# A change to a kernel

A Trainium2 kernel in Tile for eight cores. Each change is traced through the code before it is run; then its result is given, and at the end why.

## The inputs

From the reference program:

~~~python
kernel_name = 'mk_vit_tower_d1_tok_img256_r4_f80869'
~~~

The reference program's inputs, by name, type and shape, before any split over the cores:

~~~text
x: bfloat16 [16, 1, 224, 224]
L0_tok_W: bfloat16 [64, 64]
L0_tok_b: bfloat16 [64]
L0_attn_W_ih: bfloat16 [64, 64]
L0_attn_W_hh: bfloat16 [64, 64]
L0_attn_b_ih: bfloat16 [64]
L0_attn_b_hh: bfloat16 [64]
L0_ffn_gate_w: bfloat16 [64, 16]
L0_ffn_gate_b: bfloat16 [16]
L0_ffn_w1: bfloat16 [16, 64, 128]
L0_ffn_b1: bfloat16 [16, 128]
L0_ffn_w2: bfloat16 [16, 128, 64]
L0_ffn_b2: bfloat16 [16, 64]
L0_ffn_gamma: bfloat16 [64]
L0_ffn_beta: bfloat16 [64]
~~~

## The kernel

This version passes the check below.

~~~python
from contextlib import ExitStack
import ml_dtypes
import numpy as np
import concourse.bass as bass
from concourse import mybir
F32 = mybir.dt.float32
BF16 = mybir.dt.bfloat16
F16 = mybir.dt.float16
ACTF = mybir.ActivationFunctionType
ALU = mybir.AluOpType
PSUM = bass.MemoryType.PSUM
T, E = 16, 16
CH = [(0, 4), (4, 4), (8, 4), (12, 4)]
EPS = 1e-5
def input_shard_spec():
    return {"x": (None, None, ("core_a", "core_b"), "hbm")}
def _constants():
    q = np.zeros((64, 64), np.float64)
    for m in range(63):
        q[m, : m + 1] = 1.0
        q[m, m + 1] = -(m + 1)
        q[m] /= np.sqrt((m + 1) * (m + 2))
    qt = q.T
    c = np.zeros((128, 6, 128), np.float64)
    c[:64, 0, :64] = qt
    c[:64, 0, 64:] = qt
    c[64, 0, 63] = 1.0
    c[64, 0, 127] = 1.0
    c[:, 1, :] = np.eye(128)
    for j in range(2):
        s = slice(64 * j, 64 * j + 64)
        c[64 * j : 64 * j + 63, 2, j] = 1.0 / 64
        c[64 * j : 64 * j + 64, 2, 2 + j] = 1.0 / 64
        c[s, 3, s] = qt
        c[s, 4, s] = q
        c[s, 5, :64] = np.eye(64)
        c[s, 5, 64:] = np.eye(64)
    return c.reshape(128, 768).astype(np.float16)
def _selectors():
    c = np.zeros((68, 17, 128), np.float16)
    for j in range(2):
        for e in range(17):
            c[17 * j + e, e, 64 * j : 64 * j + 63] = 1.0
            c[34 + 17 * j + e, e, 64 * j + 63] = 1.0
    return c.reshape(68, 17 * 128)
def kernel(tc, ins, outs):
    with tc.manual_schedule():
        _body(tc, ins, outs)
def _body(tc, ins, outs):
    nc = tc.nc
    out = outs[0]
    PE, ACT, DVE, POOL, SP = nc.tensor, nc.scalar, nc.vector, nc.gpsimd, nc.sync
    cdram = nc.inline_tensor(_constants(), name="kconst")
    sdram = nc.inline_tensor(_selectors(), name="ksel")
    idram = nc.inline_tensor(np.eye(128).astype(ml_dtypes.bfloat16), name="kident")
    plan = []
    def at(t, fn, *a, **k):
        plan.append((t, len(plan), lambda: fn(*a, **k)))
    def run():
        for _, _, fn in sorted(plan, key=lambda p: p[:2]):
            fn()
    with ExitStack() as ctx:
        pool = ctx.enter_context(tc.tile_pool(name="sb", bufs=1))
        wk = ctx.enter_context(tc.tile_pool(name="wk", bufs=2))
        ps = ctx.enter_context(tc.tile_pool(name="ps", bufs=1, space=PSUM))
        dp = ctx.enter_context(tc.tile_pool(name="dp", bufs=1, space=bass.MemoryType.DRAM))
        def sb(shape, dt, name):
            return pool.tile(shape, dt, name=name)
        def bank(name, tag, shape=(128, 512), dt=F32):
            return ps.tile(list(shape), dt, name=name, tag=tag, bufs=4 if tag == "z" else 1)
        def mm(o, lhsT, rhs, start, stop):
            PE.matmul(o, lhsT=lhsT, rhs=rhs, start=start, stop=stop, skip_group_check=True)
        def mm1(o, lhsT, rhs):
            PE.matmul(o, lhsT=lhsT, rhs=rhs, start=True, stop=True)
        xin = sb([112, 8, 112], BF16, "xin")
        identb = sb([128, 128], BF16, "identb")
        cstA = sb([128, 3, 128], F16, "cstA")
        cstB = sb([128, 3, 128], F16, "cstB")
        sel = sb([68, 17, 128], F16, "sel")
        W = sb([64, 2, 64], BF16, "W")
        Wih = sb([64, 64], BF16, "Wih")
        Whh = sb([64, 2, 64], BF16, "Whh")
        bcol = sb([65, 1], BF16, "bcol")
        bhc = sb([128, 1], BF16, "bhc")
        boc = sb([128, 1], BF16, "boc")
        gamb = sb([128, 1], BF16, "gamb")
        w1r = sb([65, 16, 128], BF16, "w1r")
        gwr = sb([64, 16], BF16, "gwr")
        gbr = sb([98, 16], BF16, "gbr")
        w2r = sb([128, 16, 64], BF16, "w2r")
        b2r = sb([128, 2, 64], BF16, "b2r")
        def two(name):
            return ins[name][:, :].unsqueeze(1).broadcast_to([64, 2, 64])
        def col(name):
            return ins[name][:].unsqueeze(1)
        dum = sb([1, 2], F32, "dum")
        nhalf = sb([98, 4], F32, "nhalf")
        WqB = sb([128, 128], F16, "WqB")
        WTB = sb([128, 128], BF16, "WTB")
        WhhB = sb([128, 128], BF16, "WhhB")
        WihB = sb([128, 128], F16, "WihB")
        gqB = sb([128, 32], F16, "gqB")
        GG = [sb([98, 2, 128], F16, f"GG{k}") for k in range(2)]
        c3 = cdram[:, :].rearrange("p (s c) -> p s c", s=6)
        SP.dma_start(out=xin[:], in_=ins["x"][:, 0].rearrange("t (i p) w -> (t i) p w", p=8))
        ACT.dma_start(out=cstA[:], in_=c3[:, 0:3])
        DVE.memset(dum[:, 0:1], 0.0)
        ACT.activation(out=dum[:, 1:2], in_=dum[:, 0:1], func=ACTF.Tanh)
        SP.dma_start(out=W[:], in_=two("L0_tok_W"))
        for t_ in (WqB, WihB, WhhB, WTB, gqB, b2r):
            DVE.memset(t_[:], 0.0)
        DVE.memset(bcol[64:65, :], 1.0)
        POOL.dma_start(out=bcol[0:64, :], in_=col("L0_tok_b"))
        SP.dma_start(out=Wih[:], in_=ins["L0_attn_W_ih"][:, :])
        SP.dma_start(out=Whh[:], in_=two("L0_attn_W_hh"))
        POOL.dma_start(out=bhc[0:64, :], in_=col("L0_attn_b_ih"))
        POOL.dma_start(out=bhc[64:128, :], in_=col("L0_attn_b_hh"))
        SP.dma_start(out=cstB[:], in_=c3[:, 3:6])
        SP.dma_start(out=w2r[:], in_=ins["L0_ffn_w2"].rearrange("e f h -> f e h"))
        SP.dma_start(out=w1r[0:64], in_=ins["L0_ffn_w1"].rearrange("e h f -> h e f"))
        SP.dma_start(out=w1r[64:65], in_=ins["L0_ffn_b1"][:, :].unsqueeze(0))
        SP.dma_start(out=gwr[:], in_=ins["L0_ffn_gate_w"][:, :])
        SP.dma_start(out=gbr[:], in_=ins["L0_ffn_gate_b"][:].unsqueeze(0).broadcast_to([98, 16]))
        SP.dma_start(out=sel[:], in_=sdram[:, :].rearrange("p (s c) -> p s c", s=17))
        SP.dma_start(out=b2r[34:50, 0, :], in_=ins["L0_ffn_b2"][:, :])
        SP.dma_start(out=b2r[51:67, 1, :], in_=ins["L0_ffn_b2"][:, :])
        for j in (0, 64):
            SP.dma_start(out=gamb[j : j + 64, :], in_=col("L0_ffn_gamma"))
        SP.dma_start(out=boc[0:64, :], in_=col("L0_ffn_beta"))
        SP.dma_start(out=boc[64:128, :], in_=col("L0_tok_b"))
        SP.dma_start(out=identb[:], in_=idram[:, :])
        POOL.memset(nhalf[:], -0.5)
        for k in range(2):
            POOL.memset(GG[k][:], 0.0)
            POOL.memset(GG[k][:, :, 50:51], 1.0)
            POOL.memset(GG[k][:, :, 67:68], 1.0)
        C1, IDH = cstA[:, 0, :], cstA[:, 1, :]
        V12, V3 = cstA[:, 2, 0:2], cstA[:, 2, 2:4]
        QTB, QB, DUP = cstB[:, 0, :], cstB[:, 1, :], cstB[:, 2, :]
        Wd = W[:].rearrange("d a k -> d (a k)")
        Whd = Whh[:].rearrange("d a k -> d (a k)")
        def blk(dst, src, w=64, e1=DVE.tensor_copy, e2=DVE.tensor_copy):
            e1(out=dst[0:64, 0:w], in_=src[0:64])
            e2(out=dst[64:128, w : 2 * w], in_=src[64:128])
        xp = sb([112, 7, 2, 8, 8], BF16, "xp")
        xT = sb([128, T, 7, 7], BF16, "xT")
        ihT = sb([64, 64], BF16, "ihT")
        S = {}
        def xp_copy(a, cp):
            cp(
                out=xp[:, :, a],
                in_=xin[:].rearrange("n p (j a q) -> n j a p q", a=2, q=8)[:, :, a],
            )
        def wq():
            S["wq"] = bank("wq", "y0")
            mm1(S["wq"][:, 0:64], Wd, C1[0:64, 0:64])
            blk(WqB, S["wq"][:, 0:64])
        def transposes(h):
            j0, j1 = ((0, 4), (4, 7))[h]
            S["xt", h] = bank(f"xt{h}", "z", (128, 4, 112))
            for j in range(j0, j1):
                mm1(
                    S["xt", h][:, j - j0, :], xp[:, j].rearrange("n a p q -> n (a p q)"),
                    IDH[0:112, 0:112],
                )
        def xT_copy(h, t0, t1, cp):
            j0, j1 = ((0, 4), (4, 7))[h]
            src = S["xt", h][:, 0 : j1 - j0, 7 * t0 : 7 * t1]
            cp(
                out=xT[:, t0:t1, :, j0:j1].rearrange("k t i j -> k (t i) j"),
                in_=src.rearrange("k j n -> k n j"),
            )
        def wih_a():
            S["wi"] = bank("wi", "y1")
            mm1(S["wi"][0:64, 0:64], Wih[:], IDH[0:64, 0:64])
            ACT.copy(out=ihT[:], in_=S["wi"][0:64, 0:64])
        def wih_b():
            S["wh"] = bank("wh", "y0")
            mm1(S["wh"][:, 0:64], C1[0:64, :], ihT[:])
            mm1(S["wh"][:, 64:128], Whd, IDH[0:64, 0:64])
            blk(WihB, S["wh"][:, 0:64])
            blk(WhhB, S["wh"][:, 64:128])
        def xTs(t0, n):
            return xT[:, t0 : t0 + n].rearrange("k t i j -> k (t i j)")
        at(2.8, wq)
        at(2.81, xp_copy, 0, DVE.tensor_copy)
        at(2.82, xp_copy, 1, ACT.copy)
        at(3.2, transposes, 0)
        at(3.5, transposes, 1)
        at(3.6, xT_copy, 0, 0, 4, DVE.tensor_copy)
        at(3.7, xT_copy, 1, 0, 4, ACT.copy)
        at(4.2, xT_copy, 0, 4, 16, DVE.tensor_copy)
        at(4.3, xT_copy, 1, 4, 16, ACT.copy)
        at(4.5, wih_a)
        at(5.0, wih_b)
        def var_mm(sq, var_w, v_ps, n):
            for k in range(n):
                mm1(v_ps[:, 2 * k : 2 * k + 2], sq[:, 98 * k : 98 * k + 98], var_w)
        def eps_add(v_ps, n, name):
            vs = wk.tile([98, 2 * n], F32, name=f"vs{name}", tag=f"vs{n}")
            DVE.tensor_scalar(out=vs[:], in0=v_ps, scalar1=EPS, scalar2=None, op0=ALU.add)
            return vs
        def rsqrt(vs, n, name, dt):
            rs = wk.tile([98, 2 * n], dt, name=f"rs{name}", tag=f"rs{n}{dt}")
            POOL.tensor_tensor(out=rs[:], in0=vs[:], in1=nhalf[:, 0 : 2 * n], op=ALU.pow)
            return rs
        def spread(rs, b_ps, n):
            for k in range(n):
                for j in range(2):
                    mm1(
                        b_ps[64 * j : 64 * j + 64, 98 * k : 98 * k + 98],
                        rs[:, 2 * k + j : 2 * k + j + 1].broadcast_to([98, 64]), IDH[0:98, 0:98],
                    )
        u1 = [sb([128, 196], F16, f"u1_{g}") for g in range(4)]
        def bias_q(o, n):
            return (o, C1[0:65, :], bcol[:].broadcast_to([65, n]))
        def ln1(g, t):
            def h_mm():
                S["h", g] = bank(f"h{g}", "z", (128, 196))
                mm(*bias_q(S["h", g][:], 196), True, False)
                mm(S["h", g][:], WqB[:], xTs(4 * g, 4), False, True)
            def square():
                S["sq", g] = wk.tile([128, 196], BF16, name=f"sqa{g}", tag="sq")
                ACT.activation(out=S["sq", g][:], in_=S["h", g][:], func=ACTF.Square)
            def v1_copy():
                S["v1", g] = wk.tile([128, 196], F32, name=f"v1_{g}", tag=f"v1_{g}", bufs=1)
                DVE.tensor_copy(out=S["v1", g][:], in_=S["h", g][:])
            def var():
                S["vb", g] = bank(f"vb{g}", "m")
                var_mm(S["sq", g], V12, S["vb", g][0:98, 0:4], 2)
            def eps():
                S["vs", g] = eps_add(S["vb", g][0:98, 0:4], 2, f"a{g}")
            def pw():
                S["rs", g] = rsqrt(S["vs", g], 2, f"a{g}", F16)
            def spr():
                S["sp", g] = bank(f"sp{g}", "z", (128, 196))
                spread(S["rs", g], S["sp", g], 2)
            def mul():
                DVE.tensor_tensor(out=u1[g][:], in0=S["v1", g][:], in1=S["sp", g][:], op=ALU.mult)
            def x_part():
                if g % 2 == 0:
                    S["rnn", g // 2] = bank(f"rnn{g // 2}", "r", (128, 8, 49))
                    mm(
                        S["rnn", g // 2][:].rearrange("k t n -> k (t n)"), DUP,
                        bhc[:].broadcast_to([128, 392]), True, False,
                    )
                dst = S["rnn", g // 2][:, 4 * (g % 2) : 4 * (g % 2) + 4].rearrange("k t n -> k (t n)")
                mm(dst, WihB[:], u1[g][:], False, False)
            at(t, h_mm)
            at(t + 0.35, square)
            at(t + 0.4, v1_copy)
            at(t + 0.7, var)
            at(t + 0.95, eps)
            at(t + 1.15, pw)
            at(t + 2.3, spr)
            at(t + 2.65, mul)
            return x_part
        T_LN = 4.1
        T_R = 7.3
        SR = 0.52
        xpart = [ln1(g, T_LN + 1.05 * g) for g in range(4)]
        for g in range(4):
            at(max(T_LN + 1.05 * g + 3.05, T_R + 8 * SR * (g // 2) - 0.25), xpart[g])
        R = [sb([128, n, 49], F16, f"R{c}") for c, (t0, n) in enumerate(CH)]
        where = [(c, t - t0) for c, (t0, n) in enumerate(CH) for t in range(t0, t0 + n)]
        def rnn_step(t):
            dst = S["rnn", t // 8][:, t % 8, :]
            if t:
                c, tl = where[t - 1]
                mm(dst, WhhB[:], R[c][:, tl, :], False, True)
            c, tl = where[t]
            ACT.activation(out=R[c][:, tl, :], in_=dst, func=ACTF.Tanh)
        for t in range(T):
            at(T_R + SR * t, rnn_step, t)
        w1q = sb([128, 16, 128], F16, "w1q")
        gbf = sb([98, 4, 16], F32, "gbf")
        w2c = sb([128, 16, 64], BF16, "w2c")
        b2c = sb([128, 2, 64], F32, "b2c")
        b2h = sb([128, 128], F16, "b2h")
        gamf = sb([128, 1], F32, "gamf")
        def w1_prep(k):
            p_ = bank(f"w1p{k}", "z")
            mm1(p_[:], C1[0:65, :], w1r[:, 4 * k : 4 * k + 4, :].rearrange("h e f -> h (e f)"))
            DVE.tensor_scalar(
                out=w1q[:, 4 * k : 4 * k + 4, :].rearrange("h e f -> h (e f)"), in0=p_[:],
                scalar1=0.5, scalar2=None, op0=ALU.mult,
            )
        def gq_prep():
            p_ = bank("gqp", "y1")
            mm1(p_[:, 0:16], C1[0:64, :], gwr[:])
            blk(gqB, p_[:, 0:16], 16)
            POOL.tensor_copy(out=gbf[:], in_=gbr[:].unsqueeze(1).broadcast_to([98, 4, 16]))
        def center(dst, src, n, name):
            s_ = sb([128, n], F32, f"cs{name}")
            DVE.reduce_sum(out=s_[:], in_=src, axis=mybir.AxisListType.X)
            POOL.tensor_scalar(out=s_[:], in0=s_[:], scalar1=1.0 / 64, scalar2=None, op0=ALU.mult)
            POOL.tensor_tensor(
                out=dst, in0=src, in1=s_[:].unsqueeze(2).broadcast_to([128, n, 64]), op=ALU.subtract
            )
        def w2_prep():
            center(w2c[:], w2r[:], 16, "w2")
        def b2_prep():
            center(b2c[:], b2r[:], 2, "b2")
            POOL.tensor_scalar(
                out=b2h[:], in0=b2c[:].rearrange("k a h -> k (a h)"), scalar1=0.5, scalar2=None,
                op0=ALU.mult,
            )
            POOL.tensor_copy(out=gamf[:], in_=gamb[:])
        def wt_prep():
            p_ = bank("wtp", "y0")
            mm1(p_[:, 0:64], Wd, IDH[0:64, 0:64])
            blk(WTB, p_[:, 0:64])
        at(T_R + 0.3, gq_prep)
        for k in range(4):
            at(T_R + 0.5 + 0.7 * k, w1_prep, k)
        at(T_R + 3.4, w2_prep)
        at(T_R + 6.0, b2_prep)
        at(T_R + 5.0, wt_prep)
        v16 = [sb([128, 49 * n], F16, f"v16_{c}") for c, (t0, n) in enumerate(CH)]
        gT = [sb([128, 49 * n], F16, f"gT{c}") for c, (t0, n) in enumerate(CH)]
        gB, gdr = {}, {}
        for c, (t0, n) in enumerate(CH):
            if c:
                gB[c] = sb([128, 17, 49 * n], F16, f"gB{c}")
                gdr[c] = dp.tile([68, 49 * n], F16, name=f"gdr{c}")
        def gate(c, t):
            t0, n = CH[c]
            cw, nk = 49 * n, n // 2
            G = 2 * nk
            L = {}
            gg = GG[c % 2]
            sc = gg[:, 0:nk, 0:34].rearrange("n k (a e) -> n k a e", a=2)
            gp = gg[:, 0:nk, 34:68].rearrange("n k (a e) -> n k a e", a=2)
            def q_mm():
                L["q"] = bank(f"q{c}", "y1" if c == 1 else "m")
                L["qp"], L["vp"] = L["q"][:, 0:cw], L["q"][0:98, 200 : 200 + G]
                mm(*bias_q(L["qp"], cw), True, False)
                mm(L["qp"], WqB[:], xTs(t0, n), False, False)
                mm(L["qp"], QTB, R[c][:].rearrange("k t n -> k (t n)"), False, True)
            def v_copy():
                DVE.tensor_copy(out=v16[c][:], in_=L["qp"])
            def square():
                L["sq"] = wk.tile([128, cw], BF16, name=f"sqb{c}", tag="sqb")
                DVE.tensor_tensor(out=L["sq"][:], in0=v16[c][:], in1=v16[c][:], op=ALU.mult)
            def var():
                for k in range(nk):
                    mm1(
                        L["q"][0:98, 256 + 32 * k : 288 + 32 * k], v16[c][:, 98 * k : 98 * k + 98],
                        gqB[:],
                    )
                var_mm(L["sq"], V12, L["vp"], nk)
            def eps():
                L["vs"] = eps_add(L["vp"], nk, f"b{c}")
            def pw():
                L["rs"] = rsqrt(L["vs"], nk, f"b{c}", F32)
                L["rs4"] = L["rs"][:].rearrange("n (k a) -> n k a", k=nk)
            def rs_col():
                POOL.tensor_copy(out=sc[:, :, :, 16], in_=L["rs4"])
            def scale():
                L["lr"] = wk.tile([98, G, 16], F32, name=f"lr{c}", tag="lr")
                DVE.tensor_tensor(
                    out=L["lr"][:],
                    in0=L["q"][0:98, 256 : 256 + 16 * G].rearrange("n (g e) -> n g e", g=G),
                    in1=L["rs"][:].unsqueeze(2).broadcast_to([98, G, 16]), op=ALU.mult,
                )
            def bias():
                L["lg"] = wk.tile([98, G, 16], F32, name=f"lg{c}", tag="lg")
                DVE.tensor_tensor(out=L["lg"][:], in0=L["lr"][:], in1=gbf[:, 0:G], op=ALU.add)
            def top():
                L["mx"] = wk.tile([98, G, 8], F32, name=f"mx{c}", tag="mx")
                for k in range(G):
                    DVE.max(out=L["mx"][:, k, :], in_=L["lg"][:, k, :])
            def mean():
                L["sm"] = wk.tile([98, G], F32, name=f"sm{c}", tag="sm")
                DVE.tensor_tensor(
                    out=L["sm"][:], in0=L["mx"][:, :, 0], in1=L["mx"][:, :, 1], op=ALU.add
                )
            def mask():
                L["mk"] = wk.tile([98, G, 16], F32, name=f"mk{c}", tag="mk")
                DVE.tensor_tensor(
                    out=L["mk"][:], in0=L["lg"][:],
                    in1=L["mx"][:, :, 1:2].broadcast_to([98, G, 16]), op=ALU.is_ge,
                )
            def diff():
                L["dl"] = wk.tile([98, G, 16], F32, name=f"dl{c}", tag="dl")
                DVE.scalar_tensor_tensor(
                    out=L["dl"][:], in0=L["sm"][:].unsqueeze(2).broadcast_to([98, G, 16]),
                    scalar=-0.5, in1=L["lg"][:], op0=ALU.mult, op1=ALU.add,
                )
            def tanh():
                L["th"] = wk.tile([98, G, 16], F32, name=f"th{c}", tag="th")
                ACT.activation(out=L["th"][:], in_=L["dl"][:], func=ACTF.Tanh)
            def plain():
                for a in range(2):
                    DVE.scalar_tensor_tensor(
                        out=gp[:, :, a, 0:16],
                        in0=L["th"][:].rearrange("n (k a) e -> n k a e", a=2)[:, :, a, :],
                        scalar=1.0, in1=L["mk"][:].rearrange("n (k a) e -> n k a e", a=2)[:, :, a, :],
                        op0=ALU.add, op1=ALU.mult,
                    )
            def scaled():
                DVE.tensor_tensor(
                    out=sc[:, :, :, 0:16], in0=gp[:, :, :, 0:16],
                    in1=L["rs4"].unsqueeze(3).broadcast_to([98, nk, 2, 16]), op=ALU.mult,
                )
            def trans():
                L["t"] = bank(f"t{c}", "m", (128, cw))
                for k in range(nk):
                    mm1(L["t"][:, 98 * k : 98 * k + 98], gg[:, k, :], IDH[0:98, 0:98])
            def g_copy():
                ACT.copy(out=gT[c][:], in_=L["t"][:])
            def put():
                SP.dma_start(out=gdr[c][:], in_=gT[c][0:68, :])
            def get(j):
                for r0, r1, d0, d1 in ((17 * j, 17 * j + 17, 0, 63), (34 + 17 * j, 51 + 17 * j, 63, 64)):
                    SP.dma_start(
                        out=gB[c][64 * j + d0 : 64 * j + d1].rearrange("p e n -> p (e n)"),
                        in_=gdr[c][r0:r1, :].rearrange("e n -> (e n)").unsqueeze(0)
                        .broadcast_to([d1 - d0, 17 * cw]),
                    )
            for dt, fn in (
                (0.27, q_mm), (0.65, v_copy), (1.0, square), (1.25, var), (1.45, eps), (1.65, pw),
                (2.8, rs_col), (2.75, scale), (3.0, bias), (3.2, top), (3.6, mean), (3.7, mask),
                (3.85, diff), (4.05, tanh), (4.35, plain), (4.65, scaled), (4.9, trans), (5.25, g_copy),
            ):
                at(t + dt, fn)
            if c:
                at(t + 5.6, put)
                at(t + 7.6, get, 0)
                at(t + 7.65, get, 1)
        def moe(c, t, P, tx):
            t0, n = CH[c]
            cw = 49 * n
            ge = 392 // cw
            NG = 16 // ge
            L = {}
            def xs_alloc():
                L["xs"] = wk.tile([128, 17, cw], F16, name=f"xs{c}", tag=f"xs{n}")
            def xs_psum(e0, ne):
                b_ = bank(f"gb{c}_{e0}", "z", (128, ge, cw))
                for e in range(ne):
                    mm1(b_[:, e], sel[:, e0 + e, :], gT[c][0:68, :])
                DVE.tensor_tensor(
                    out=L["xs"][:, e0 : e0 + ne, :],
                    in0=v16[c][:].unsqueeze(1).broadcast_to([128, ne, cw]), in1=b_[:, 0:ne], op=ALU.mult,
                )
            def xs_sbuf(e0, ne):
                DVE.tensor_tensor(
                    out=L["xs"][:, e0 : e0 + ne, :],
                    in0=v16[c][:].unsqueeze(1).broadcast_to([128, ne, cw]),
                    in1=gB[c][:, e0 : e0 + ne, :], op=ALU.mult,
                )
            def first(p):
                if p == 0:
                    L["y"] = [bank(f"y{c}_{r}", f"y{r}", (128, cw)) for r in range(2)]
                L["z", p] = [bank(f"z{c}_{p}_{j}", "z", (128, ge, cw)) for j in range(2)]
                for el in range(ge):
                    e = ge * p + el
                    for j in range(2):
                        for f in range(2):
                            mm(
                                L["z", p][j][64 * f : 64 * f + 64, el],
                                w1q[64 * j : 64 * j + 64, e, 64 * f : 64 * f + 64],
                                L["xs"][64 * j : 64 * j + 64, e, :], True, True,
                            )
            def evac(p, j):
                h_ = wk.tile([128, ge * cw], BF16, name=f"h{c}_{p}_{j}", tag="h", bufs=8)
                L["h", p, j] = h_
                hd = h_[:].rearrange("f (e n) -> f e n", e=ge)
                if j == 1 and p % 2 == 1:
                    DVE.tensor_relu(out=hd, in_=L["z", p][j][:])
                else:
                    ACT.activation(out=hd, in_=L["z", p][j][:], func=ACTF.Relu)
            def second(p):
                for el in range(ge):
                    e = ge * p + el
                    for j in range(2):
                        for r in range(2):
                            mm(
                                L["y"][r][64 * j : 64 * j + 64, :],
                                w2c[64 * r : 64 * r + 64, e, :],
                                L["h", p, j][64 * r : 64 * r + 64, el * cw : (el + 1) * cw],
                                e == 0, e == 15 and r == 1,
                            )
            def rest():
                mm(L["y"][0][:], b2h[:], gT[c][:], False, False)
                mm(L["y"][0][:], QB, L["xs"][:, 16, :], False, True)
            if c == 0:
                at(tx, xs_alloc)
                for p in range(NG):
                    at(tx + max(0, p - 1) * P, xs_psum, ge * p, ge)
                at(tx + NG * P, xs_psum, 16, 1)
            else:
                at(tx, xs_alloc)
                for p in range(NG):
                    ne = ge if p < NG - 1 else ge + 1
                    at(tx + (p + 0.5) * P, xs_sbuf, ge * p, ne)
            for p in range(NG):
                at(t + p * P, first, p)
                at(t + p * P + 0.4, evac, p, 0)
                at(t + p * P + 0.41, evac, p, 1)
                at(t + (p + 2) * P + 0.05, second, p)
            at(t + (NG + 1) * P + 0.1, rest)
            return L
        mine = [sb([98, n // 2, 128], BF16, f"mine{c}") for c, (t0, n) in enumerate(CH)]
        recv = [[sb([14, 8, 896], BF16, f"recv{c}_{k}") for k in range(n // 2)] for c, (t0, n) in enumerate(CH)]
        def finish(c, t, M, cc):
            t0, n = CH[c]
            cw, nk = 49 * n, n // 2
            L = {}
            def res():
                L["b"] = bank(f"ob{c}", "r")
                L["hr"], L["vp"] = L["b"][:, 256 : 256 + cw], L["b"][0:98, 200 : 200 + 2 * nk]
                mm(L["hr"], DUP, boc[:].broadcast_to([128, cw]), True, False)
                mm(L["hr"], WTB[:], xTs(t0, n), False, False)
                mm(L["hr"], IDH, R[c][:].rearrange("k t n -> k (t n)"), False, True)
            def half():
                L["y1"] = wk.tile([128, cw], F32, name=f"y1_{c}", tag="y1")
                ACT.copy(out=L["y1"][:], in_=M["y"][1][:])
            def total():
                L["yy"] = wk.tile([128, cw], F32, name=f"yy{c}", tag="yy")
                DVE.tensor_tensor(out=L["yy"][:], in0=L["y1"][:], in1=M["y"][0][:], op=ALU.add)
            def square():
                L["sq"] = wk.tile([128, cw], BF16, name=f"sqc{c}", tag="sqc")
                ACT.activation(out=L["sq"][:], in_=L["yy"][:], func=ACTF.Square)
            def var():
                var_mm(L["sq"], V3, L["vp"], nk)
            def eps():
                L["vs"] = eps_add(L["vp"], nk, f"c{c}")
            def pw():
                L["rs"] = rsqrt(L["vs"], nk, f"c{c}", F16)
            def spr():
                spread(L["rs"], L["b"][:, 0:cw], nk)
            def norm():
                L["t1"] = wk.tile([128, cw], F32, name=f"t1{c}", tag="t1")
                DVE.scalar_tensor_tensor(
                    out=L["t1"][:], in0=L["yy"][:], scalar=gamf[:, 0:1], in1=L["b"][:, 0:cw],
                    op0=ALU.mult, op1=ALU.mult,
                )
            def add():
                L["o"] = wk.tile([128, cw], BF16, name=f"o{c}", tag="o")
                DVE.tensor_tensor(out=L["o"][:], in0=L["t1"][:], in1=L["hr"], op=ALU.add)
            def trans():
                L["op"] = bank(f"op{c}", "r", (98, nk, 128), BF16)
                for k in range(nk):
                    PE.transpose(L["op"][:, k, :], L["o"][:, 98 * k : 98 * k + 98], identb[:])
            def m_copy():
                ACT.copy(out=mine[c][:], in_=L["op"][:])
            def send():
                L["inc"] = 0
                for k in range(nk):
                    L["inc"] += cc.remote_dma_broadcast_einops(
                        recv[c][k][:], mine[c][:, k, :], remote_sem=cc.sems[c],
                        repeat="R (p j) f -> S p R (j f)", sizes={"j": 7},
                    )
            def store():
                cc.wait_inc(cc.sems[c], L["inc"], acquire=[r[:] for r in recv[c]])
                for k in range(nk):
                    for tl in range(2):
                        (SP, ACT)[tl].dma_start(
                            out=out[t0 + 2 * k + tl].rearrange("(a i b j) d -> i a (b j d)", a=4, i=7, b=2),
                            in_=recv[c][k][7 * tl : 7 * tl + 7].rearrange("i (a b) f -> i a (b f)", a=4),
                        )
            for dt, fn in (
                (-0.5, res), (0.0, half), (0.35, total), (0.75, square), (1.1, var), (1.35, eps),
                (1.5, pw), (2.6, spr), (2.95, norm), (3.3, add), (3.6, trans), (3.95, m_copy),
                (4.3, send), (6.5, store),
            ):
                at(t + dt, fn)
        with tc.collective(
            replica_groups=[list(range(8))], shared_outs=[r[:] for rc in recv for r in rc], sems=len(CH)
        ) as cc:
            P = 0.72
            tm = 0
            for c, (t0, n) in enumerate(CH):
                tg = max(T_R + SR * (t0 + n - 1), (0, 0, 16.4, 21.8)[c])
                gate(c, tg)
                ready = tg + 6.3 if c == 0 else tg + 11.2
                tm = max(ready, tm)
                NG = 16 // (392 // (49 * n))
                M = moe(c, tm, P, tm - 0.9 if c == 0 else max(tm - NG * P * 0.75, tg + 10.5))
                finish(c, tm + (NG + 2.3) * P, M, cc)
                tm += NG * P
            run()
~~~

## The check

Each version is built for the chip and then run in the instruction-level simulator with its race detector on. The run must end, and the outputs must be finite and agree with the reference within bounds. A version can fail by a data race, a semaphore race, a deadlock, NaN or inf, wrong values, a read of memory that it has not written, or a refusal by the build. The simulator fills memory that was never written with NaN and refuses most reads of bytes that still belong to an earlier tile. Tile gives a tile its slot at its first write; tiles of one tag take their slots in the order in which the code first writes them, while other ready work may be reordered; a deadlock over slots is found when the kernel is built.

## Change 1, to the kernel above

~~~diff
--- before.py
+++ after.py
@@ -115,10 +115,10 @@
         SP.dma_start(out=Whh[:], in_=two("L0_attn_W_hh"))
         POOL.dma_start(out=bhc[0:64, :], in_=col("L0_attn_b_ih"))
         POOL.dma_start(out=bhc[64:128, :], in_=col("L0_attn_b_hh"))
+        SP.dma_start(out=w1r[0:64], in_=ins["L0_ffn_w1"].rearrange("e h f -> h e f"))
+        SP.dma_start(out=w1r[64:65], in_=ins["L0_ffn_b1"][:, :].unsqueeze(0))
         SP.dma_start(out=cstB[:], in_=c3[:, 3:6])
         SP.dma_start(out=w2r[:], in_=ins["L0_ffn_w2"].rearrange("e f h -> f e h"))
-        SP.dma_start(out=w1r[0:64], in_=ins["L0_ffn_w1"].rearrange("e h f -> h e f"))
-        SP.dma_start(out=w1r[64:65], in_=ins["L0_ffn_b1"][:, :].unsqueeze(0))
         SP.dma_start(out=gwr[:], in_=ins["L0_ffn_gate_w"][:, :])
         SP.dma_start(out=gbr[:], in_=ins["L0_ffn_gate_b"][:].unsqueeze(0).broadcast_to([98, 16]))
         SP.dma_start(out=sel[:], in_=sdram[:, :].rearrange("p (s c) -> p s c", s=17))
@@ -175,24 +175,24 @@
             mm1(S["wi"][0:64, 0:64], Wih[:], IDH[0:64, 0:64])
             ACT.copy(out=ihT[:], in_=S["wi"][0:64, 0:64])
         def wih_b():
-            S["wh"] = bank("wh", "y0")
+            S["wh"] = bank("wh", "y1")
             mm1(S["wh"][:, 0:64], C1[0:64, :], ihT[:])
             mm1(S["wh"][:, 64:128], Whd, IDH[0:64, 0:64])
             blk(WihB, S["wh"][:, 0:64])
             blk(WhhB, S["wh"][:, 64:128])
         def xTs(t0, n):
             return xT[:, t0 : t0 + n].rearrange("k t i j -> k (t i j)")
-        at(2.8, wq)
         at(2.81, xp_copy, 0, DVE.tensor_copy)
-        at(2.82, xp_copy, 1, ACT.copy)
-        at(3.2, transposes, 0)
-        at(3.5, transposes, 1)
-        at(3.6, xT_copy, 0, 0, 4, DVE.tensor_copy)
-        at(3.7, xT_copy, 1, 0, 4, ACT.copy)
-        at(4.2, xT_copy, 0, 4, 16, DVE.tensor_copy)
+        at(2.82, xp_copy, 1, DVE.tensor_copy)
+        at(2.9, wq)
+        at(3.3, transposes, 0)
+        at(3.6, transposes, 1)
+        at(3.9, xT_copy, 0, 0, 4, DVE.tensor_copy)
+        at(4.1, xT_copy, 1, 0, 4, ACT.copy)
+        at(4.15, xT_copy, 0, 4, 16, DVE.tensor_copy)
         at(4.3, xT_copy, 1, 4, 16, ACT.copy)
-        at(4.5, wih_a)
-        at(5.0, wih_b)
+        at(4.35, wih_a)
+        at(5.5, wih_b)
         def var_mm(sq, var_w, v_ps, n):
             for k in range(n):
                 mm1(v_ps[:, 2 * k : 2 * k + 2], sq[:, 98 * k : 98 * k + 98], var_w)
@@ -214,7 +214,7 @@
         u1 = [sb([128, 196], F16, f"u1_{g}") for g in range(4)]
         def bias_q(o, n):
             return (o, C1[0:65, :], bcol[:].broadcast_to([65, n]))
-        def ln1(g, t):
+        def ln1(g):
             def h_mm():
                 S["h", g] = bank(f"h{g}", "z", (128, 196))
                 mm(*bias_q(S["h", g][:], 196), True, False)
@@ -239,28 +239,26 @@
                 DVE.tensor_tensor(out=u1[g][:], in0=S["v1", g][:], in1=S["sp", g][:], op=ALU.mult)
             def x_part():
                 if g % 2 == 0:
-                    S["rnn", g // 2] = bank(f"rnn{g // 2}", "r", (128, 8, 49))
+                    S["rnn", g // 2] = bank(f"rnn{g // 2}", ("r", "y0")[g // 2], (128, 8, 49))
                     mm(
                         S["rnn", g // 2][:].rearrange("k t n -> k (t n)"), DUP,
                         bhc[:].broadcast_to([128, 392]), True, False,
                     )
                 dst = S["rnn", g // 2][:, 4 * (g % 2) : 4 * (g % 2) + 4].rearrange("k t n -> k (t n)")
                 mm(dst, WihB[:], u1[g][:], False, False)
-            at(t, h_mm)
-            at(t + 0.35, square)
-            at(t + 0.4, v1_copy)
-            at(t + 0.7, var)
-            at(t + 0.95, eps)
-            at(t + 1.15, pw)
-            at(t + 2.3, spr)
-            at(t + 2.65, mul)
-            return x_part
-        T_LN = 4.1
-        T_R = 7.3
-        SR = 0.52
-        xpart = [ln1(g, T_LN + 1.05 * g) for g in range(4)]
+            at((4.43, 4.65, 5.6, 5.75)[g], h_mm)
+            at((4.78, 5.0, 5.95, 6.3)[g], square)
+            at((5.03, 6.05, 7.5, 7.85)[g], v1_copy)
+            at((5.13, 5.3, 6.3, 6.65)[g], var)
+            at((5.42, 5.6, 6.6, 7.55)[g], eps)
+            at((5.62, 6.61, 7.6, 8.6)[g], pw)
+            at((6.75, 7.72, 8.75, 9.75)[g], spr)
+            at((7.2, 8.2, 9.2, 10.2)[g], mul)
+            at((7.6, 8.6, 9.6, 10.6)[g], x_part)
+        T_R = 7.95
+        SR = 0.5
         for g in range(4):
-            at(max(T_LN + 1.05 * g + 3.05, T_R + 8 * SR * (g // 2) - 0.25), xpart[g])
+            ln1(g)
         R = [sb([128, n, 49], F16, f"R{c}") for c, (t0, n) in enumerate(CH)]
         where = [(c, t - t0) for c, (t0, n) in enumerate(CH) for t in range(t0, t0 + n)]
         def rnn_step(t):
@@ -281,10 +279,11 @@
         def w1_prep(k):
             p_ = bank(f"w1p{k}", "z")
             mm1(p_[:], C1[0:65, :], w1r[:, 4 * k : 4 * k + 4, :].rearrange("h e f -> h (e f)"))
-            DVE.tensor_scalar(
-                out=w1q[:, 4 * k : 4 * k + 4, :].rearrange("h e f -> h (e f)"), in0=p_[:],
-                scalar1=0.5, scalar2=None, op0=ALU.mult,
-            )
+            w1d = w1q[:, 4 * k : 4 * k + 4, :].rearrange("h e f -> h (e f)")
+            if k % 2:
+                DVE.tensor_scalar(out=w1d, in0=p_[:], scalar1=0.5, scalar2=None, op0=ALU.mult)
+            else:
+                ACT.mul(out=w1d, in_=p_[:], mul=0.5)
         def gq_prep():
             p_ = bank("gqp", "y1")
             mm1(p_[:, 0:16], C1[0:64, :], gwr[:])
@@ -307,15 +306,15 @@
             )
             POOL.tensor_copy(out=gamf[:], in_=gamb[:])
         def wt_prep():
-            p_ = bank("wtp", "y0")
+            p_ = bank("wtp", "z")
             mm1(p_[:, 0:64], Wd, IDH[0:64, 0:64])
             blk(WTB, p_[:, 0:64])
-        at(T_R + 0.3, gq_prep)
         for k in range(4):
-            at(T_R + 0.5 + 0.7 * k, w1_prep, k)
-        at(T_R + 3.4, w2_prep)
-        at(T_R + 6.0, b2_prep)
-        at(T_R + 5.0, wt_prep)
+            at((5.95, 6.4, 7.1, 8.1)[k], w1_prep, k)
+        at(8.7, gq_prep)
+        at(11.05, w2_prep)
+        at(13.65, b2_prep)
+        at(14.55, wt_prep)
         v16 = [sb([128, 49 * n], F16, f"v16_{c}") for c, (t0, n) in enumerate(CH)]
         gT = [sb([128, 49 * n], F16, f"gT{c}") for c, (t0, n) in enumerate(CH)]
         gB, gdr = {}, {}
@@ -328,6 +327,7 @@
             cw, nk = 49 * n, n // 2
             G = 2 * nk
             L = {}
+            EW = DVE if c < 2 else POOL
             gg = GG[c % 2]
             sc = gg[:, 0:nk, 0:34].rearrange("n k (a e) -> n k a e", a=2)
             gp = gg[:, 0:nk, 34:68].rearrange("n k (a e) -> n k a e", a=2)
@@ -341,7 +341,7 @@
                 DVE.tensor_copy(out=v16[c][:], in_=L["qp"])
             def square():
                 L["sq"] = wk.tile([128, cw], BF16, name=f"sqb{c}", tag="sqb")
-                DVE.tensor_tensor(out=L["sq"][:], in0=v16[c][:], in1=v16[c][:], op=ALU.mult)
+                EW.tensor_tensor(out=L["sq"][:], in0=v16[c][:], in1=v16[c][:], op=ALU.mult)
             def var():
                 for k in range(nk):
                     mm1(
@@ -365,14 +365,14 @@
                 )
             def bias():
                 L["lg"] = wk.tile([98, G, 16], F32, name=f"lg{c}", tag="lg")
-                DVE.tensor_tensor(out=L["lg"][:], in0=L["lr"][:], in1=gbf[:, 0:G], op=ALU.add)
+                EW.tensor_tensor(out=L["lg"][:], in0=L["lr"][:], in1=gbf[:, 0:G], op=ALU.add)
             def top():
                 L["mx"] = wk.tile([98, G, 8], F32, name=f"mx{c}", tag="mx")
                 for k in range(G):
                     DVE.max(out=L["mx"][:, k, :], in_=L["lg"][:, k, :])
             def mean():
                 L["sm"] = wk.tile([98, G], F32, name=f"sm{c}", tag="sm")
-                DVE.tensor_tensor(
+                EW.tensor_tensor(
                     out=L["sm"][:], in0=L["mx"][:, :, 0], in1=L["mx"][:, :, 1], op=ALU.add
                 )
             def mask():
@@ -399,12 +399,12 @@
                         op0=ALU.add, op1=ALU.mult,
                     )
             def scaled():
-                DVE.tensor_tensor(
+                EW.tensor_tensor(
                     out=sc[:, :, :, 0:16], in0=gp[:, :, :, 0:16],
                     in1=L["rs4"].unsqueeze(3).broadcast_to([98, nk, 2, 16]), op=ALU.mult,
                 )
             def trans():
-                L["t"] = bank(f"t{c}", "m", (128, cw))
+                L["t"] = bank(f"t{c}", "r" if c in (1, 2) else "m", (128, cw))
                 for k in range(nk):
                     mm1(L["t"][:, 98 * k : 98 * k + 98], gg[:, k, :], IDH[0:98, 0:98])
             def g_copy():
@@ -418,16 +418,17 @@
                         in_=gdr[c][r0:r1, :].rearrange("e n -> (e n)").unsqueeze(0)
                         .broadcast_to([d1 - d0, 17 * cw]),
                     )
+            slow = 1.0 if c < 2 else 1.35
             for dt, fn in (
-                (0.27, q_mm), (0.65, v_copy), (1.0, square), (1.25, var), (1.45, eps), (1.65, pw),
-                (2.8, rs_col), (2.75, scale), (3.0, bias), (3.2, top), (3.6, mean), (3.7, mask),
-                (3.85, diff), (4.05, tanh), (4.35, plain), (4.65, scaled), (4.9, trans), (5.25, g_copy),
+                (0.23, q_mm), (0.58, v_copy), (0.95, square), (1.28, var), (1.55, eps), (1.75, pw),
+                (2.84, rs_col), (2.83, scale), (3.08, bias), (3.35, top), (3.83, mean), (3.9, mask),
+                (4.04, diff), (4.3, tanh), (4.58, plain), (4.92, scaled), (5.18, trans), (5.52, g_copy),
             ):
-                at(t + dt, fn)
+                at(t + dt * slow, fn)
             if c:
-                at(t + 5.6, put)
-                at(t + 7.6, get, 0)
-                at(t + 7.65, get, 1)
+                at(t + 5.9 * slow, put)
+                at(t + 5.9 * slow + 2.0, get, 0)
+                at(t + 5.9 * slow + 2.05, get, 1)
         def moe(c, t, P, tx):
             t0, n = CH[c]
             cw = 49 * n
@@ -467,7 +468,7 @@
                 h_ = wk.tile([128, ge * cw], BF16, name=f"h{c}_{p}_{j}", tag="h", bufs=8)
                 L["h", p, j] = h_
                 hd = h_[:].rearrange("f (e n) -> f e n", e=ge)
-                if j == 1 and p % 2 == 1:
+                if c and j == 1 and p % 2 == 1:
                     DVE.tensor_relu(out=hd, in_=L["z", p][j][:])
                 else:
                     ACT.activation(out=hd, in_=L["z", p][j][:], func=ACTF.Relu)
@@ -557,28 +558,29 @@
                 cc.wait_inc(cc.sems[c], L["inc"], acquire=[r[:] for r in recv[c]])
                 for k in range(nk):
                     for tl in range(2):
-                        (SP, ACT)[tl].dma_start(
+                        (SP, ACT if t0 + n == T else SP)[tl].dma_start(
                             out=out[t0 + 2 * k + tl].rearrange("(a i b j) d -> i a (b j d)", a=4, i=7, b=2),
                             in_=recv[c][k][7 * tl : 7 * tl + 7].rearrange("i (a b) f -> i a (b f)", a=4),
                         )
+            slow = 1.0 if t0 + n == T else 1.2
             for dt, fn in (
-                (-0.5, res), (0.0, half), (0.35, total), (0.75, square), (1.1, var), (1.35, eps),
-                (1.5, pw), (2.6, spr), (2.95, norm), (3.3, add), (3.6, trans), (3.95, m_copy),
-                (4.3, send), (6.5, store),
+                (-0.2, res), (0.0, half), (0.36, total), (0.78, square), (1.2, var), (1.45, eps),
+                (1.65, pw), (2.75, spr), (3.15, norm), (3.6, add), (4.05, trans), (4.4, m_copy),
+                (4.8, send), (7.2, store),
             ):
-                at(t + dt, fn)
+                at(t + dt * slow, fn)
         with tc.collective(
             replica_groups=[list(range(8))], shared_outs=[r[:] for rc in recv for r in rc], sems=len(CH)
         ) as cc:
-            P = 0.72
-            tm = 0
+            tm = T_R + 3 * SR + 6.9
             for c, (t0, n) in enumerate(CH):
-                tg = max(T_R + SR * (t0 + n - 1), (0, 0, 16.4, 21.8)[c])
+                P = 0.86 if c == 0 else 0.75
+                tg = (T_R + 3 * SR, T_R + 7 * SR + 0.6, 16.8, 21.8)[c]
                 gate(c, tg)
-                ready = tg + 6.3 if c == 0 else tg + 11.2
-                tm = max(ready, tm)
+                if c:
+                    tm = max(tg + (11.2 if c == 1 else 13.5), tm)
                 NG = 16 // (392 // (49 * n))
-                M = moe(c, tm, P, tm - 0.9 if c == 0 else max(tm - NG * P * 0.75, tg + 10.5))
+                M = moe(c, tm, P, tm - 0.9 if c == 0 else max(tm - NG * P * 0.75, tm - 0.7 if c == 1 else 0))
                 finish(c, tm + (NG + 2.3) * P, M, cc)
                 tm += NG * P
             run()
~~~

### Trace

1. Hunks in diff order.
   - DMA loads: the two `w1r` loads move ahead of `cstB` and `w2r`.
   - `wih_b`: bank tag y0 becomes y1. Prologue times change, and `xp_copy` 1 moves to DVE.
   - `ln1`: per-g time tables, with `rnn1` on tag y0. T_R = 7.95, SR = 0.5.
   - `w1_prep`: even k goes through `ACT.mul`. `wtp` moves to tag z, and the prep times become absolute.
   - `gate`: `EW` is POOL for c ≥ 2. `t1` and `t2` use tag r. Offsets are scaled by `slow` (1.35 for c ≥ 2), including `put` and `get`.
   - `moe`: for c = 0, all `evac` on ACT.
   - `finish`: store queues change, and offsets are scaled by 1.2 except in the last chunk.
   - Driver: new `tm`, `P`, `tg` and `tx` expressions.

2. DMA order. `w1r` is written by its two loads and first read by `w1_prep(0)` at 5.95. Each load is traced ahead of its readers, so Tile's RAW tracking orders them whatever the queue position. Closed.

3. Program order is `sorted(plan, key=lambda p: p[:2])`, so the times fix which access is traced first. Tags y0 and y1:
   - y0: `wq` at 2.9, `rnn1` first written at 9.6 and last read at 7.95 + 7.5 = 15.45, then chunk 0's y tile.
   - y1: `wi` 4.35, `wh` 5.5, `gqp` 8.7, `q1` 12.28 to 14.88, then chunk 0's y tile.
   - Chunk 0 calls `first(0)` at 16.35, with the first y write in `second(0)` at 18.12. No overlap.

4. Tag m, one slot. `var` 0 writes at 5.13, `var` 1 at 5.3, and `eps` 0 reads at 5.42. Can PE waiting in `var` 1 block `eps` 0? `eps` 0 is on DVE and needs only `var` 0. DVE's preceding work is `v1_copy` 0 at 5.03, which needs `h0` from 4.43. There is no cycle, only a wait. Later: `vb3` is read at 7.55, `q0` runs 9.68 to 12.28, `t0` 14.63 to 14.97, `q2` 17.11 to 20.62, `q3` 22.11 to 25.62, and `t3` starts at 28.79. Closed.

5. Tag z, four slots. By 6.75 (`spr` 0), `h2` and `h3` are alive until 7.5 and 7.85, while `w1p0` and `w1p1` have been read at 5.95 and 6.4. Would `spr` 0 wait for `v1_copy` 2, which follows `mul` 0 on DVE? Slots come from a free pool and two are free, so it need not. `w1p2` at 7.1 takes another. `wtp` at 14.55 is consumed by its own copies. Closed.

6. RNN. `x_part` runs at 7.6, 8.6, 9.6 and 10.6, after `mul` at 7.2, 8.2, 9.2 and 10.2. Step 4 at 9.95 follows `x_part` 1, step 8 at 11.95 follows `x_part` 2, and step 12 at 13.95 follows `x_part` 3. The one `start=True` per bank is the bias over all 392 columns, so the later adds meet set bits, as the Trainium skill's PSUM page describes for a first matmul over a bank. `sq`, `vs2` and `rs2` reuse: the third square at 5.95 follows `var` 0 at 5.13, `eps` 2 at 6.6 follows `pw` 0 at 5.62, and `pw` 2 at 7.6 follows `spr` 0 at 6.75. Closed.

7. New operands. `ACT.mul` reads fp32 PSUM and writes F16 SBUF, which ScalarE may do. POOL `square` (v16), `bias` (lr, gbf), `mean` (mx) and `scaled` (GG, rs) touch SBUF tiles only. The PSUM page bars GpSimd from PSUM, and no PSUM operand appears: `scale` and `v_copy` stay on DVE. Legal.

8. Driver numbers. cw = 196, ge = 2, NG = 8.
   - c = 0: `tm` = 7.95 + 1.5 + 6.9 = 16.35, P = 0.86. Afterwards `tm` = 23.23.
   - c = 1: tg = 12.05, `tm` = max(23.25, 23.23) = 23.25, P = 0.75. Afterwards 29.25.
   - c = 2: tg = 16.8, `tm` = max(30.3, 29.25) = 30.3. Afterwards 36.3.
   - c = 3: tg = 21.8, `tm` = max(35.3, 36.3) = 36.3.

9. Tag r: `rnn0` is last read at 11.45. `t1` runs 17.23 to 17.57 and `t2` 23.79 to 24.25. `ob0` runs 24.97 to 29.53, with `op0` to 30.49. `ob1` starts at 30.735, `op1` ends at 36.255, `ob2` starts at 37.785, `op2` ends at 43.305 and `ob3` starts at 43.825. Disjoint.

10. y handover c = 0 to 1: `second(0)` writes at 24.8, before `half` at 25.21 and `total` at 25.64. ACT's preceding `evac` at 25.15 needs `first(2)` at 24.75, already ahead on PE. DVE's `scale` 3 at 25.62 needs PE work from 23.53. No cycle. For c = 1 to 2, the write at 31.85 follows `total` at 31.41. For c = 2 to 3, the write at 37.85 waits for 38.025 and 38.457; the earlier ACT and DVE work needs `first(1)` at most. Closed.

11. Chunk 0 `xs`: `gT[0]` is written at 14.97, `xs_psum` starts at 15.45, and `first(0)` is at 16.35. Group 7 is filled at 20.61 and read at 22.37, and row 16 is filled at 22.33 before `rest` at 24.19. Closed.

12. Is `gB` filled before `xs_sbuf` reads it? Writer: `at(t + 5.9 * slow + 2.0, get, 0)`. Reader: `at(tx + (p + 0.5) * P, xs_sbuf, ge * p, ne)`. The new `tx` is `max(tm - NG * P * 0.75, tm - 0.7 if c == 1 else 0)`, so the old floor `tg + 10.5` is gone.
   - c = 1: get at 12.05 + 7.9 = 19.95 and 20.0. tx = max(18.75, 22.55) = 22.55, p = 0 reads at 22.925. Good.
   - c = 3: get at 21.8 + 7.965 + 2.0 = 31.765 and 31.815. tx = 36.3 - 4.5 = 31.8, first read 32.175. Good.
   - c = 2: get at 16.8 + 7.965 + 2.0 = 26.765 and 26.815. tx = 30.3 - 4.5 = 25.8, and p = 0 reads at 25.8 + 0.375 = 26.175. The read precedes both writes. p = 1 at 26.925 follows them.

13. Could another writer cover `gB[2][:, 0:2, :]`? `gB[c] = sb([128, 17, 49 * n], F16, f"gB{c}")` is a tile of its own name, never memset; `get` is its only writer. At 26.175 DVE reads a tile with no earlier write. Tile can order only what was traced earlier, so the later DMA becomes a WAR follower and not a producer.

14. Remaining: the stores use SP for early chunks and are traced after `cc.wait_inc`. The `h` tiles peak well under 8. `xs` reuse by c = 2 at 26.175 follows `rest` of c = 0 at 24.19. No further fault.

15. Weighing: the waits of steps 4, 5 and 10 are possible stalls that close. Step 12 is certain, because trace order is fixed by the plan. Chunk 2's first `xs_sbuf` reads `gB[2]` before it has ever been written. The expected failure is a read of unwritten memory, met before any NaN could reach an output.

Verdict before the run: it reads memory that it has not written, or goes out of bounds (chance of passing: 3 in 100).

### Result

The version read memory that it had not written, or went out of bounds.

~~~text
concourse.bass_interp.WorkerFailure: Worker process crashed during simulation: 1 (exit code 1), 2 (exit code 1), 3 (exit code 1), 4 (exit code 1), 5 (exit code 1), 6 (exit code 1), 7 (exit code 1), 8 (exit code 1)
Worker 1 raised RuntimeError: Attempt to read data for sbuf tensor gB2_198 (id: 58) accessed memory that's uninitialized
(The other workers' errors are in this exception's `raised`, and on stderr.)
~~~

## Trying a fix

Step 12 found this fault: `gB2_198` in the message of worker 1 is `gB[2]`, whose `xs_sbuf` at 26.175 precedes its `get` calls at 26.765 and 26.815. The other workers' errors are not printed. The dropped floor `tg + 10.5` has to return for the later chunks.

~~~diff
--- before.py
+++ after.py
@@ -581,5 +581,5 @@
                     tm = max(tg + (11.2 if c == 1 else 13.5), tm)
                 NG = 16 // (392 // (49 * n))
-                M = moe(c, tm, P, tm - 0.9 if c == 0 else max(tm - NG * P * 0.75, tm - 0.7 if c == 1 else 0))
+                M = moe(c, tm, P, tm - 0.9 if c == 0 else max(tm - NG * P * 0.75, tm - 0.7 if c == 1 else tg + 10.5))
                 finish(c, tm + (NG + 2.3) * P, M, cc)
                 tm += NG * P
~~~

Chunk 2 gets a `tx` of 27.3 and reads `gB[2]` first at 27.675, after both `get` calls. Chunk 3 gets 32.3 and reads at 32.675, after 31.815. The last groups, at 32.925 and 37.925, still precede `first(7)` at 35.55 and 41.55. The `xs` slots were released by `rest` at 24.19 and 30.1. No tile or bank is added; the small risk is a later fault that the stopped simulation did not reach. Chance of passing: 90 in 100.

The patched version passed the check.

The run confirms that chunk 2's first multiply is now traced behind both `get` calls and that no later fault stops the check; the patched version was not run on a chip. It cures the fault. The cause says the floor "has to return for the later chunks", but only chunk 2 needed it: chunk 3 read at 32.175, after 31.815. Its `tx` is now 32.3, 0.5 later than in change 1, and chunk 2's first read stands at 27.675, where any time after 26.815 would do.

## Why change 1 failed

Tile orders an instruction only against accesses traced earlier, and the plan traces calls in time order through `sorted(plan, key=lambda p: p[:2])`. A read planned ahead of its only writer therefore has no producer. Before the change `tx` was at least `tg + 10.5` for chunks 1 to 3, while the last `get` stood at `t + 7.65` with `t` equal to `tg`.

A chip would be harmed too (not run): the multiply would take stale SBUF bytes for experts 0 and 1.

The trace in hindsight. The forecast was right. Step 12 decided it, with the two writes set against the first read for chunks 1, 2 and 3. Step 13 closed the only escape, another writer of the tile. The first run showed that the build completed and that the simulator reached this read, but it did not exercise the later handovers in steps 9 and 10. The patched version ran to the end, so those handovers were exercised there, the y tiles from chunk 2 to chunk 3 included, and no second fault appeared.

To carry over. When a plan sorted by time fixes the trace order and a change rescales a producer's offset or drops a floor on the consumer's start, recompute for every chunk the last write against the first read of each staged tile.
